# Graph network on 6250 nodes: neighbour means, edge messages, normalised rows

A Trainium2 kernel in raw Bass, and a series of changes to it. Each change is traced through the code, then its result is given.

The kernel turns edges into count matrices. For each group of 8 destination nodes it gathers a window of 384 edge codes, compares their lanes and codes with `iota_code` to make `lane_hot` and `code_hot`, and multiplies these into `cnt_ps`. The scalar engine moves the counts into `A_sb`, and the tensor engine multiplies node features by them, over 14 superblocks of 448 nodes, for a first and a second layer. A last phase gathers rows of `p_d` for each group of 1024 edges, forms messages, adds them into `acc` and writes the normalised rows. Each engine runs its own program, and semaphores such as `hot_ready`, `counts_moved`, `h2_ready` and `x2_ready` order the shared buffers.

## The inputs

The reference program's inputs, by name, type and shape:

~~~text
x: float32 [6250, 64]
src: int32 [206250]
dst: int32 [206250]
edge_attr_64: float32 [206250, 64]
L0_gnn_W_l1: float32 [64, 128]
L0_gnn_b_l1: float32 [128]
L0_gnn_W_r1: float32 [64, 128]
L0_gnn_W_l2: float32 [128, 128]
L0_gnn_b_l2: float32 [128]
L0_gnn_W_r2: float32 [128, 128]
L0_gnn_W_out: float32 [128, 64]
L0_gnn_b_out: float32 [64]
L1_gnn_u: float32 [256, 64]
L1_gnn_W1a: float32 [128, 64]
L1_gnn_b1a: float32 [64]
L1_gnn_W1b: float32 [64, 64]
L1_gnn_b1b: float32 [64]
L1_gnn_W2a: float32 [192, 64]
L1_gnn_b2a: float32 [64]
L1_gnn_W2b: float32 [64, 64]
L1_gnn_b2b: float32 [64]
~~~

## The kernel

This version passes the check below. Parts that the changes do not touch are left out, as marked.

~~~python
from contextlib import ExitStack
import math
import concourse.bass as bass
from concourse import mybir
F32 = mybir.dt.float32
BF16 = mybir.dt.bfloat16
FP16 = mybir.dt.float16
I32 = mybir.dt.int32
I16 = mybir.dt.int16
ALU = mybir.AluOpType
ACT = mybir.ActivationFunctionType
AX_X = mybir.AxisListType.X
P = 128
N = 6250
E = 206250
F = 64
H = 128
EPS = 1e-5
ALPHA = 1.6732632423543772848170429916717
SCALE = 1.0507009873554804934193349852946
LN_ALPHA = math.log(ALPHA)
SRC_BLOCKS = -(-N // P)
GROUP = 8
CODES = SRC_BLOCKS * GROUP
CHUNKS = 3
ROW = 32
WROWS = CHUNKS * P // ROW
EPP = 51 * ROW
TROWS = P * EPP // ROW
NO_NODE = 20000
SB_GROUPS = 56
SBN = SB_GROUPS * GROUP
NSB = 14
PAIRS = NSB // 2
BODIES = 7
BG = SB_GROUPS // BODIES
BH = SRC_BLOCKS // BODIES
SLOTS = 4
CH = 112
NCH = SBN // CH
NPAD = NSB * SBN
EG = 1024
EJ = EG // P
NEG = -(-E // EG)
ETAIL = E - (NEG - 1) * EG
WIN = 64
assert NPAD >= N and SRC_BLOCKS == BODIES * BH and NCH * CH == SBN
def build(nc, x, src, dst, edge_attr, Wl1, bl1, Wr1, Wl2, bl2, Wr2, Wout, bout,
          u, W1a, b1a, W1b, b1b, W2a, b2a, W2b, b2b, out, PH=9):
    def dram(name, shape, dt):
        return nc.dram_tensor(name, shape, dt, kind="Internal").ap()
# ... lines 52 to 57 left out
    with ExitStack() as ctx:
        def sb(name, shape, dt):
            return ctx.enter_context(nc.sbuf_tensor(name, shape, dt))
        def sem(name):
            return ctx.enter_context(nc.semaphore(name))
        def bank(name, shape, dt=F32):
            return ctx.enter_context(nc.psum_tensor(name, shape, dt))
# ... lines 65 to 135 left out
        def over(at, n, dt):
            return A_raw[:, at // 2:(at + n * 4) // 2].bitcast(dt)
# ... lines 138 to 148 left out
        def edge_buf(n, parts=P):
            w = A_raw[0:parts, 2 * at[0]:2 * (at[0] + n)].bitcast(F32)
            at[0] += n
            return w
        NB = 3
# ... lines 154 to 232 left out
        def Asb(half):
            return A_sb[:, half, :].rearrange("p (b n) -> p b n", n=SBN)
        def by_node(t, m):
            return t[bass.ds(m * SBN, SBN), :].rearrange("(c q) f -> q c f", q=CH)
        LAST = (NSB - 1) * SBN
        LCH = (N - LAST) // CH
        LREST = N - LAST - LCH * CH
        @block.sync
        def _(sp):
# ... lines 242 to 270 left out
            def store_h(m, half):
                sp.wait_ge(h_split, m + 1)
                sp.dma_start(by_node(h1_d, m), hs[:, :, :]).then_inc(h_stored, 16)
                for part in range(3):
                    sp.dma_start(by_node(hp_d[part], m), hpart[:, part, :, :]).then_inc(h_stored, 16)
            def superblock(s, half, layer):
                if layer:
                    if not isinstance(s, int):
                        sp.wait_ge(xT_ready, s - 3)
                    sp.dma_start(xm[:, half, :, :], by_node(x, s - 2)).then_inc(xm_in[half], 16)
                sp.wait_ge(counts_moved, (s + 1) * SB_GROUPS + 2)
                sp.dma_start(A_d[bass.ds(s, 1), :, :].rearrange("a p n -> (a p) n"), A_sb[:, half, :]).then_inc(A_stored[half], 16)
                if layer:
                    store_h(s - 2, half)
# ... lines 285 to 291 left out
            sp.wait_ge(xT_ready, NSB - 3)
            sp.dma_start(xm[:, 0, :, :], by_node(x, NSB - 2)).then_inc(xm_in[0], 16)
            sp.wait_ge(xT_ready, NSB - 2)
            def last_rows(rows, done):
                sp.dma_start(rows[:, 0:LCH, :], x[LAST:LAST + LCH * CH, :].rearrange("(c q) f -> q c f", q=CH)).then_inc(done, 16)
                sp.dma_start(rows[0:LREST, LCH, :], x[LAST + LCH * CH:N, :]).then_inc(done, 16)
# ... lines 298 to 315 left out
            sp.dma_start(A_sb[:, 0, :], A_d[0]).then_inc(A_in[0], 16)
            for part in range(3):
                sp.dma_start(Hsb[:, part], hp_d[part, 0:SRC_BLOCKS * P, :].rearrange("(b p) f -> p b f", p=P)).then_inc(parts_in, 16)
            sp.dma_start(A_sb[:, 1, :], A_d[1]).then_inc(A_in[1], 16)
            def load_hx(m, half):
                sp.dma_start(h1m[half][:, :, :], by_node(h1_d, m)).then_inc(hx_in[half], 16)
                sp.dma_start(xm[:, half, :, :], by_node(x, m)).then_inc(hx_in[half], 16)
            load_hx(0, 0)
            def superblock2(s, half):
                sp.wait_ge(agg2_ready, s)
                if not (isinstance(s, int) and s == NSB - 1):
                    sp.dma_start(A_sb[:, 1 - half, :], A_d[bass.ds(s + 1, 1), :, :].rearrange("a p n -> (a p) n")).then_inc(A_in[1 - half], 16)
                    sp.wait_ge(x2_ready, s + 1)
                    load_hx(s, half)
                else:
                    sp.wait_ge(x2_ready, NSB)
                    sp.dma_start(h1m[1][:, :, :], by_node(h1_d, NSB - 1)).then_inc(hx_in[1], 16)
                    last_rows(xm[:, 1], hx_in[1])
                sp.wait_ge(p_ready, s)
                sp.dma_start(by_node(p_d, s - 1), pc[:, :, :]).then_inc(p_stored, 16)
            with sp.Fori(0, PAIRS - 1) as j:
                superblock2(j * 2 + 1, 1)
                superblock2(j * 2 + 2, 0)
            superblock2(NSB - 1, 1)
            sp.wait_ge(p_ready, NSB)
            sp.dma_start(by_node(p_d, NSB - 1), pc[:, :, :]).then_inc(p_stored, 16)
            sp.wait_ge(agg2_ready, NSB)
            def load_attr(g, k):
                sp.dma_start(attr[k], edge_attr[bass.ds(g * EG, EG), :].rearrange("(p j) f -> p (j f)", p=P)).then_inc(attr_in[k], 16)
            for k in range(NB):
                load_attr(k, k)
            with sp.Fori(1, gE // NB) as r:
                for k in range(NB):
                    sp.wait_ge(attr_turned, r * NB + (k - NB + 1))
                    load_attr(r * NB + k, k)
            sp.wait_ge(attr_turned, gE - NB + 1)
            te = gE * EG
            sp.dma_start(attr[0][0:ETAIL // EJ, :], edge_attr[te:te + ETAIL // EJ * EJ, :].rearrange("(p j) f -> p (j f)", j=EJ)).then_inc(attr_in[0], 16)
            sp.dma_start(attr[0][ETAIL // EJ:ETAIL // EJ + 1, 0:ETAIL % EJ * F], edge_attr[te + ETAIL // EJ * EJ:E, :].rearrange("(p j) f -> p (j f)", p=1)).then_inc(attr_in[0], 16)
            with sp.Fori(0, NSB - 1) as m:
                sp.wait_ge(row_made, m + 1)
                sp.dma_start(by_node(out, m), yv[:, :, :]).then_inc(row_stored, 16)
            sp.wait_ge(row_made, NSB)
            sp.dma_start(out[LAST:LAST + LCH * CH, :].rearrange("(c q) f -> q c f", q=CH), yv[:, 0:LCH, :]).then_inc(row_stored, 16)
            sp.dma_start(out[LAST + LCH * CH:N, :], yv[0:LREST, LCH, :]).then_inc(row_stored, 16)
            sp.wait_ge(row_stored, 16 * (NSB + 1))
        @block.gpsimd
        def _(pool):
            pool.memset(src_i, 0).then_inc(pads_set, 1)
            pool.memset(dst_i, NO_NODE).then_inc(pads_set, 1)
            pool.memset(x_rows, 0.0).then_inc(pads_set, 1)
            pool.memset(Wedge[:, :], 0.0).then_inc(pads_set, 1)
            pool.iota(iota_i[:, :], [[1, 512]], 0, 0).then_inc(iota_set, 1)
            pool.memset(ident[:, :], 0.0).then_inc(iota_set, 1)
            pool.memset(zrow[:, :], 0.0).then_inc(iota_set, 1)
# ... lines 371 to 377 left out
            pool.iota(thr[:, :], [[GROUP * P, 8]], 0, GROUP, allow_small_or_imprecise_dtypes=True).then_inc(iota_set, 1)
            pool.iota(code0[:, :], [[P, 8]], 0, 1, allow_small_or_imprecise_dtypes=True).then_inc(iota_set, 1)
            pool.memset(shift_b[:, :], -SCALE * ALPHA).then_inc(ones_set, 1)
            pool.memset(ln_alpha[:, :], LN_ALPHA).then_inc(ones_set, 1)
# ... lines 382 to 384 left out
            def gather_windows(n):
                pool.wait_ge(rows_ready, n + 1)
                pool.sem_inc(pool_at, 1)
                for j in range(WROWS):
                    pool.indirect_dma_start(
                        out=win[:, j, :], out_offset=None, in_=table,
                        in_offset=bass.IndirectOffsetOnAxis(ap=rows12[:, 0, j:j + 1], axis=0)).then_inc(win_in, 16)
# ... lines 392 to 419 left out
                split_h(pair * 2 - 1)
            pool.wait_ge(rows_ready, PAIRS + 1)
            pool.memset(src_e[:, NEG - 1, :], 0).then_inc(pads_set, 1)
            pool.memset(dst_e[:, NEG - 1, :], NO_NODE).then_inc(pads_set, 1)
            split_h(NSB - 2)
            split_h(NSB - 1)
            pool.wait_ge(hot_ready, NSB * SB_GROUPS)
            pool.wait_ge(groups_summed, NSB * SB_GROUPS + SLOTS)
            pool.wait_ge(win_turned, PAIRS + 1)
            with pool.Fori(0, NSB) as m:
                pool.wait_ge(x2_ready, m + 3)
                pool.sem_inc(pool_at, 1)
                pool.tensor_copy(x2all[:, bass.ds(m, 1), :, :].rearrange("p a c f -> p (a c) f"), x2c[:, :, :]).then_inc(x2_kept, 1)
            pool.wait_ge(agg2_ready, NSB)
            pool.memset(acc[:, :], 0.0).then_inc(acc_zero, 1)
            for k in range(NB):
                pool.memset(msg[k][:, :, F:F + 1], 1.0).then_inc(acc_zero, 1)
            pool.wait_ge(edges_in, 96)
            pool.wait_ge(p_stored, 16 * NSB)
            def gather(g, k):
                for j in range(EJ):
                    pool.indirect_dma_start(
                        out=gath[k][:, j * F:(j + 1) * F], out_offset=None, in_=p_d,
                        in_offset=bass.IndirectOffsetOnAxis(ap=src_cur[k][:, j:j + 1], axis=0)).then_inc(gath_in[k], 16)
            for k in range(NB):
                pool.wait_ge(idx_made, k + 1)
                gather(k, k)
            with pool.Fori(1, (NEG - 1) // NB) as r:
                for k in range(NB):
                    pool.wait_ge(z_made, r * NB + (k - NB + 1))
                    pool.wait_ge(idx_made, r * NB + (k + 1))
                    pool.sem_inc(pool_at, 1)
                    gather(r * NB + k, k)
            pool.wait_ge(z_made, NEG - NB)
            pool.wait_ge(idx_made, NEG)
            gather(NEG - 1, 0)
        @block.scalar
        def _(act):
            act.wait_ge(iota_set, 9)
            act.activation(iota_code[:, :, :], iota_i[:, 0:CODES].unsqueeze(2).to_broadcast([P, CODES, CHUNKS]), ACT.Copy, bias=1.0).then_inc(consts, 1)
            act.activation(iota_w[:, :], iota_i[:, 0:WIN], ACT.Copy).then_inc(consts, 1)
            act.wait_ge(x_in, 32)
            act.activation(X12[:, :, 0:F], x_rows.rearrange("p (b f) -> p b f", f=F), ACT.Copy).then_inc(x1_made, 1)
            def move_windows(n):
                act.wait_ge(win_turned, n + 1)
                act.sem_inc(act_at, 1)
                cols = bass.ds(n * P, P)
                act.activation(laneT[:, cols, :], t_ps[:, 0:CHUNKS * P].rearrange("p (k g) -> p g k", g=P), ACT.Copy).then_inc(win_moved, 1)
                act.activation(codeT[:, cols, :], t2_ps[:, 0:CHUNKS * P].rearrange("p (k g) -> p g k", g=P), ACT.Relu).then_inc(win_moved, 1)
            def move_xT(m):
                act.wait_ge(xT_ready, m + 1)
                act.activation(xTs[0:F, :], t_ps[0:F, 0:SBN], ACT.Copy).then_inc(xT_moved, 1)
            def move_agg(s, half):
                act.wait_ge(agg_ready, s + 1)
                act.activation(aggS[:, half, :], agg_ps[:, 0:SBN], ACT.Copy).then_inc(agg_moved, 1)
                act.activation(agg3S[:, half, :], agg3_ps[0:F + 1, 0:SBN], ACT.Copy).then_inc(agg_moved, 1)
            def superblock(s, half, mult=True, layer=True):
                dest = Asb(half)
                with act.Fori(0, BODIES) as b:
                    for k in range(BG):
                        act.wait_ge(groups_summed, (s * BODIES + b) * BG + (k + 1 + SLOTS))
                        act.sem_inc(act_at, 1)
                        act.activation(dest[:, :, bass.ds((b * BG + k) * GROUP, GROUP)],
                                       cnt_ps[k % 2][:, 0:CODES].rearrange("p (b j) -> p b j", j=GROUP),
                                       ACT.Copy).then_inc(counts_moved, 1)
                if mult:
                    move_agg(s - 1, 1 - half)
                if layer:
                    move_xT(s - 2)
            move_windows(0)
            superblock(0, 0, False, False)
            move_windows(1)
            superblock(1, 1, True, False)
            def pair_of(pair):
                act.wait_ge(A_stored[0], pair * 16)
                act.sem_inc(act_at, 1)
                superblock(pair * 2, 0)
                move_windows(pair + 1)
                act.wait_ge(A_stored[1], pair * 16)
                act.sem_inc(act_at, 1)
                superblock(pair * 2 + 1, 1)
# ... lines 501 to 505 left out
            act.wait_ge(wt_turned, 1)
            act.activation(WbT[:, 0:F], t_ps[0:F, 0:F], ACT.Copy, scale=SCALE).then_inc(wt_moved, 1)
            def layer2(m, s=None):
                act.wait_ge(hT_turned, m + 1)
                act.activation(hTs[:, :], t_ps[:, 0:SBN], ACT.Copy).then_inc(hT_moved, 1)
                act.wait_ge(h2_turned, m + 1)
                act.activation(h2T, t2_ps[:, 0:SBN], ACT.Copy).then_inc(h2_moved, 1)
                act.wait_ge(var_ready, m + 1)
                act.activation(st[:, 3, :], st[:, 2, :], ACT.Sqrt, bias=eps_t[0:CH, 0:1], scale=1.0 / F).then_inc(std_ready, 1)
                act.wait_ge(x2_turned, m + 1)
                act.activation(x2T, cnt_ps[1][0:F, 0:SBN], ACT.Copy).then_inc(x2_moved, 1)
                if s is not None:
                    move_agg2(s)
            def move_agg2(s):
                act.wait_ge(agg2_ready, s + 1)
                act.activation(g2S, agg_ps[:, 0:SBN], ACT.Copy).then_inc(agg2_moved, 1)
            move_agg2(0)
            with act.Fori(1, NSB) as s:
                layer2(s - 1, s)
            layer2(NSB - 1)
            def indices(g, k):
                act.activation(src_cur[k][:, :], src_e[:, bass.ds(g, 1), :].rearrange("p a j -> p (a j)"), ACT.Copy).then_inc(idx_made, 1)
            def edge_group(g, k, ahead=True):
                act.wait_ge(attr_turned, g + 1)
                act.activation(attrT[k], t_ps[:, 0:EJ * F], ACT.Copy).then_inc(attr_moved, 1)
                act.wait_ge(z_made, g + 1)
                act.activation(ex, zs, ACT.Exp, bias=ln_alpha[:, 0:1]).then_inc(selu_act, 1)
                act.activation(rl, zs, ACT.Relu).then_inc(selu_act, 1)
                if ahead:
                    indices(g + NB, k)
# ... lines 536 to 546 left out
            def copy_sums(m, half):
                act.activation(accS[half], acc[:, bass.ds(m * SBN, SBN)], ACT.Copy).then_inc(accS_moved, 1)
            def first_half(m):
                act.wait_ge(zq_made, m + 1)
                act.activation(ex4, yv4, ACT.Exp, bias=ln_alpha[0:CH, 0:1]).then_inc(selu4, 1)
                act.activation(rl4, yv4, ACT.Relu).then_inc(selu4, 1)
            def second_half(m):
                act.wait_ge(msg4_turned, m + 1)
                act.activation(x2T, t_ps[0:F, 0:SBN], ACT.Copy).then_inc(msg4_moved, 1)
                act.wait_ge(var4, m + 1)
                act.activation(st[:, 3, :], st[:, 2, :], ACT.Sqrt, bias=eps_t[0:CH, 0:1], scale=1.0 / F).then_inc(std4, 1)
            copy_sums(0, 0)
            first_half(0)
            with act.Fori(0, NSB - 1) as m:
# ... lines 561 to 563 left out
                act.wait_ge(msg4_turned, m + 1)
                act.activation(x2T, t_ps[0:F, 0:SBN], ACT.Copy).then_inc(msg4_moved, 1)
                first_half(m + 1)
                act.wait_ge(var4, m + 1)
                act.activation(st[:, 3, :], st[:, 2, :], ACT.Sqrt, bias=eps_t[0:CH, 0:1], scale=1.0 / F).then_inc(std4, 1)
            second_half(NSB - 1)
        @block.tensor
        def _(pe):
# ... lines 572 to 574 left out
            def turn_windows(n):
                pe.wait_ge(rel_ready, (n + 1) * 2)
                if not isinstance(n, int) or n > 0:
                    pe.wait_ge(win_moved, n * 2)
                for k in range(CHUNKS):
                    pe.transpose(t_ps[:, k * P:(k + 1) * P], rel[:, 0, k * P:(k + 1) * P], ident[:, :])
                for k in range(CHUNKS):
                    ins = pe.transpose(t2_ps[:, k * P:(k + 1) * P], rel[:, 1, k * P:(k + 1) * P], ident[:, :])
                ins.then_inc(win_turned, 1)
            def open_agg(s):
                if not isinstance(s, int) or s > 0:
                    pe.wait_ge(agg_moved, s * 2)
                pe.matmul(agg_ps[:, 0:SBN], zrow[:, 0:P], zrow[:, 0:SBN], start=True, stop=False, skip_group_check=True)
                pe.matmul(agg3_ps[:, 0:SBN], zrow[:, 0:P], zrow[:, 0:SBN], start=True, stop=False, skip_group_check=True)
# ... lines 589 to 610 left out
            def superblock(s, half, build=True, mult=True, with_layer=True):
                if mult:
                    open_agg(s - 1)
                    pe.wait_ge(counts_moved, s * SB_GROUPS + 2)
                    pe.sem_inc(pe_at, 1)
                with pe.Fori(0, BODIES) as b:
                    for k in range(BG):
                        if build:
                            G = (s * BODIES + b) * BG + (k + 1)
                            pe.wait_ge(hot_ready, G)
                            pe.wait_ge(counts_moved, G)
                            for c in range(CHUNKS):
                                ins = pe.matmul(cnt_ps[k % 2][:, 0:CODES], lane_hot[:, k % SLOTS, :, c],
                                                code_hot[:, k % SLOTS, :, c], start=(c == 0), stop=(c == CHUNKS - 1))
                            ins.then_inc(groups_summed, 1)
                        if mult and k < BH:
                            rhs = Asb(1 - half)[:, bass.ds(b * BH + k, 1), :].rearrange("p a n -> p (a n)")
                            l1 = X12[:, bass.ds(b * BH + k, 1), :].rearrange("p a n -> p (a n)")
                            l2 = X3[:, bass.ds(b * BH + k, 1), :].rearrange("p a n -> p (a n)")
                            pe.matmul(agg_ps[:, 0:SBN], l1, rhs, start=False, stop=True, skip_group_check=True)
                            pe.matmul(agg3_ps[0:F + 1, 0:SBN], l2, rhs, start=False, stop=True, skip_group_check=True)
                if mult:
                    pe.matmul(agg3_ps[0:F + 1, 0:SBN], zrow[:, 0:F + 1], zrow[:, 0:SBN], start=False, stop=True, skip_group_check=True).then_inc(agg_ready, 1)
                if with_layer:
                    layer(s - 2, half)
# ... lines 636 to 658 left out
            pe.wait_ge(wts_made, 2)
            pe.matmul(t2_ps[0:F + 1, 2 * F:3 * F], WbT[:, :], W2am[:, :], start=True, stop=True, skip_group_check=True).then_inc(wts_ready, 1)
            pe.wait_ge(wts_made, 5)
            def sums2(s, half, m=None):
                if not isinstance(s, int) or s > 0:
                    pe.wait_ge(agg2_moved, s)
# ... lines 665 to 669 left out
                for b in range(BODIES):
                    for blk in range(b * BH, (b + 1) * BH):
                        for part in range(3):
                            ins = pe.matmul(agg_ps[:, 0:SBN], Hsb[:, part, blk, :], Asb(half)[:, blk, :], start=False,
                                            stop=(part == 2), skip_group_check=True)
                    if b == BODIES - 1:
                        ins.then_inc(agg2_ready, 1)
                    if m is not None:
                        layer2(m, b, 1 - half)
            def layer2(m, b, half):
                chunks = [slice(c * CH, (c + 1) * CH) for c in range(NCH)]
                if b == 0:
                    pe.wait_ge(hx_in[half], (m // 2 + 1) * 32 + (16 if m == NSB - 1 else 0) if isinstance(m, int) else (m - half) * 16 + 32)
                    for c in range(NCH):
                        ins = pe.transpose(t_ps[:, chunks[c]], h1m[half][:, c, :], ident[0:CH, 0:CH])
                    ins.then_inc(hT_turned, 1)
                    pe.wait_ge(agg2_moved, m + 1)
                    for c in range(NCH):
                        ins = pe.matmul(u_ps[0:CH, c * H:(c + 1) * H], g2S[:, chunks[c]], Wl2s[:, :], start=True, stop=True)
                    ins.then_inc(u2_ready, 1)
                if b == 1:
                    pe.wait_ge(hT_moved, m + 1)
                    for c in range(NCH):
                        ins = pe.matmul(v_ps[0:CH, c * H:(c + 1) * H], hTs[:, chunks[c]], Wr2s[:, :], start=True, stop=True)
                    ins.then_inc(v2_ready, 1)
                if b == 2:
                    pe.wait_ge(h2_ready, m + 1)
                    for c in range(NCH):
                        ins = pe.transpose(t2_ps[:, chunks[c]], hs[:, c, :], ident[0:CH, 0:CH])
                    ins.then_inc(h2_turned, 1)
                if b == 3:
                    pe.wait_ge(h2_moved, m + 1)
                    for c in range(NCH):
                        ins = pe.matmul(cnt_ps[0][0:CH, c * F:(c + 1) * F], h2T[:, chunks[c]], Wouts[:, :], start=True, stop=True)
                    ins.then_inc(o_ready, 1)
                if b == 5:
                    pe.wait_ge(x2_ready, m + 3)
                    pe.sem_inc(pe_at, 1)
                    for c in range(NCH):
                        ins = pe.transpose(cnt_ps[1][0:F, chunks[c]], x2c[:, c, :], ident[0:CH, 0:CH])
                    ins.then_inc(x2_turned, 1)
                if b == 6:
                    pe.wait_ge(x2_moved, m + 1)
                    for c in range(NCH):
                        ins = pe.matmul(agg3_ps[0:CH, c * 2 * F:(c + 1) * 2 * F], x2T[:, chunks[c]], Wxx[:, :], start=True, stop=True)
                    ins.then_inc(pq_ready, 1)
            pe.wait_ge(parts_in, 48)
            sums2(0, 0)
            with pe.Fori(0, PAIRS - 1) as j:
                sums2(j * 2 + 1, 1, j * 2)
                sums2(j * 2 + 2, 0, j * 2 + 1)
            sums2(NSB - 1, 1, NSB - 2)
            for b in range(BODIES):
                layer2(NSB - 1, b, 1)
            pe.wait_ge(base_made, 1)
            pe.matmul(t2_ps[:, 0:NEG], ones_r[:, :], base_f[:, :], start=True, stop=True).then_inc(bases_ready, 1)
            def edge_group(g, k, z_ps, s_ps, first=False):
                if isinstance(g, int):
# ... lines 728 to 754 left out
            def sums_times(m):
                pe.wait_ge(accS_moved, m + 1)
                for c in range(NCH):
                    ins = pe.matmul(u_ps[0:CH, c * F:(c + 1) * F], accS[0][:, chunks[c]], Wc[:, :], start=True, stop=True)
                ins.then_inc(m_ready, 1)
            def turn_msg(m):
                pe.wait_ge(msg4_made, m + 1)
                pe.sem_inc(pe_at, 1)
                for c in range(NCH):
                    ins = pe.transpose(t_ps[0:F, chunks[c]], msg4[:, c * F:(c + 1) * F], ident[0:CH, 0:CH])
                ins.then_inc(msg4_turned, 1)
            def last_product(m):
                pe.wait_ge(msg4_moved, m + 1)
                for c in range(NCH):
                    ins = pe.matmul(v_ps[0:CH, c * F:(c + 1) * F], x2T[:, chunks[c]], W2bs[:, :], start=True, stop=True)
                ins.then_inc(y_ready, 1)
# ... lines 771 to 778 left out
        def _(dve):
            n0 = [0]
            def step(ins):
                n0[0] += 1
                ins.then_inc(dve0, 1)
                dve.wait_ge(dve0, n0[0])
            dve.sem_inc(x2_ready, 2)
            dve.wait_ge(dst_in, 32)
            dve.tensor_copy(f16, dst_i.rearrange("p (r c) -> p r c", c=ROW)[:, :, 0]).then_inc(firsts_made, 1)
            dve.tensor_scalar(grp_i, dst_i, 3, None, ALU.arith_shift_right).then_inc(dve0, 1)
            dve.tensor_scalar(pos_i, dst_i, GROUP - 1, None, ALU.bitwise_and).then_inc(dve0, 1)
            dve.wait_ge(src_in, 32)
            dve.tensor_scalar(lane_i, src_i, P - 1, None, ALU.bitwise_and).then_inc(dve0, 1)
            dve.tensor_scalar(blk_i, src_i, 7, None, ALU.arith_shift_right).then_inc(dve0, 1)
            n0[0] = 4
            dve.wait_ge(dve0, 4)
            step(dve.scalar_tensor_tensor(code_a, grp_i, float(CODES), pos_i, ALU.mult, ALU.add))
            r3 = lambda ap: ap.rearrange("p (r c) -> p r c", c=ROW)
            dve.scalar_tensor_tensor(comb[:, :, ROW:2 * ROW], r3(blk_i), float(GROUP), r3(code_a), ALU.mult, ALU.add).then_inc(dve0, 1)
            dve.tensor_copy(comb[:, :, 0:ROW], r3(lane_i)).then_inc(dve0, 1)
            n0[0] += 2
            dve.wait_ge(dve0, n0[0])
            dve.sem_inc(table_made, 1)
            def find_windows(n, first=False):
                dve.tensor_scalar(junk, firsts, thr[:, bass.ds(n, 1)], None, ALU.is_lt, ALU.add,
                                  accum_out=below[:, bass.ds(n, 1)]).then_inc(win_dve, 1)
                dve.wait_ge(win_dve, n * 3 + 1)
                dve.tensor_scalar(start[:, bass.ds(n, 1)], below[:, bass.ds(n, 1)], -1.0, 0.0, ALU.add, ALU.max).then_inc(win_dve, 1)
                dve.wait_ge(win_dve, n * 3 + 2)
                if not first:
                    dve.wait_ge(win_in, n * (16 * WROWS))
                dve.tensor_scalar(rows12[:, 0, :], iota_w[:, 0:WROWS], start[:, bass.ds(n, 1)], None, ALU.add).then_inc(rows_ready, 1)
            def rel_windows(n):
                dve.wait_ge(win_in, (n + 1) * (16 * WROWS))
                dve.tensor_scalar(start[:, bass.ds(n, 1)], code0[:, bass.ds(n, 1)], float(CODES), -1.0, ALU.mult, ALU.add).then_inc(win_dve, 1)
                dve.wait_ge(win_dve, n * 3 + 3)
                r4 = rel.rearrange("p a (r c) -> p a r c", c=ROW)
                dve.tensor_scalar(r4[:, 0], win[:, :, 0:ROW], 1.0, None, ALU.add).then_inc(rel_ready, 1)
                dve.tensor_scalar(r4[:, 1], win[:, :, ROW:2 * ROW], start[:, bass.ds(n, 1)], 2040.0, ALU.subtract, ALU.min).then_inc(rel_ready, 1)
            def superblock(s, with_layer=True):
                with dve.Fori(0, BODIES) as b:
                    for k in range(BG):
                        g = s * SB_GROUPS + b * BG + k
                        dve.wait_ge(groups_summed, g + 1)
                        dve.tensor_tensor(lane_hot[:, k % SLOTS], iota_code[:, 0:P, :],
                                          laneT[:, bass.ds(g, 1), :].to_broadcast([P, P, CHUNKS]), ALU.is_equal)
                        dve.tensor_tensor(code_hot[:, k % SLOTS], iota_code[:, :, :],
                                          codeT[:, bass.ds(g, 1), :].to_broadcast([P, CODES, CHUNKS]), ALU.is_equal).then_inc(hot_ready, 1)
                if with_layer:
                    layer(s - 2)
            def grid(ap, f):
                return ap[0:CH, 0:NCH * f].rearrange("p (c f) -> p c f", f=f)
            def wide(ap, f):
                return ap.unsqueeze(2).to_broadcast([CH, NCH, f])
            def every(ap, f):
                return ap.unsqueeze(1).to_broadcast([CH, NCH, f])
            def layer(m):
                i = [0]
                def link(ins):
                    i[0] += 1
                    ins.then_inc(layer_dve, 1)
                    dve.wait_ge(layer_dve, m * 6 + i[0])
                dve.wait_ge(uv_ready, m + 1)
                link(dve.tensor_scalar(ctmp[:, :], t_ps[0:CH, SBN:SBN + NCH], 1.0, None, ALU.max))
                link(dve.reciprocal(inv_c[:, :], ctmp[:, :]))
                link(dve.tensor_tensor(inv[:, bass.ds(m, 1), :].rearrange("p a c -> p (a c)"), inv_c[:, :], zero_c[:, :], ALU.add))
# ... lines 845 to 847 left out
                if not isinstance(m, int) or m > 0:
                    dve.wait_ge(h_stored, m * 64)
                dve.tensor_scalar(hs[:, :, :], ht[:, :, :], 0.0, None, ALU.max).then_inc(h_ready, 1)
            dve.wait_ge(iota_set, 9)
            dve.wait_ge(firsts_in, 16)
            dve.wait_ge(consts, 2)
            step(dve.memset(zero_c[:, :], 0.0))
            find_windows(0, True)
# ... lines 856 to 863 left out
            find_windows(1)
            dve.wait_ge(win_moved, 2)
            superblock(0, False)
            rel_windows(1)
            dve.wait_ge(win_moved, 4)
            superblock(1, False)
            with dve.Fori(1, PAIRS) as pair:
                find_windows(pair + 1)
                superblock(pair * 2)
                rel_windows(pair + 1)
                dve.wait_ge(win_moved, pair * 2 + 4)
                dve.sem_inc(dve_at, 1)
                superblock(pair * 2 + 1)
            layer(NSB - 2)
            layer(NSB - 1)
            dve.wait_ge(w2_in, 16 * 18)
            dve.tensor_scalar(u0b[:, :], shift_b[:, :], 0.0, u0[:, 0:1], ALU.mult, ALU.add).then_inc(wts_made, 1)
            dve.wait_ge(wt_turned, 1)
            dve.tensor_tensor(WbT[:, F:F + 1], v_ps[0:F, 0:1], b1bcol[:, :], ALU.add).then_inc(wts_made, 1)
            dve.wait_ge(wts_ready, 1)
            dve.tensor_tensor(c2[:, :], t2_ps[0:CH, 0:F], b2as[:, :], ALU.add).then_inc(wts_made, 1)
            dve.tensor_copy(Wc[:, :], t2_ps[0:F + 1, 2 * F:3 * F]).then_inc(wts_made, 1)
            dve.tensor_scalar(W2bs[:, :], W2bs[:, :], SCALE, None, ALU.mult).then_inc(wts_made, 1)
            step(dve.tensor_tensor(b2bs[:, :], t2_ps[0:CH, F:2 * F], b2bs[:, :], ALU.add))
            def normalise(link, to, var, std, m):
                link(dve.tensor_reduce(st[:, 0, :], yv[:, :, :], AX_X, ALU.add))
                link(dve.tensor_scalar(st[:, 1, :], st[:, 0, :], -1.0 / F, None, ALU.mult))
                link(dve.tensor_tensor(yd[:, :, :], yv[:, :, :], wide(st[:, 1, :], F), ALU.add))
                link(dve.tensor_tensor(yv[:, :, :], yd[:, :, :], yd[:, :, :], ALU.mult))
                dve.tensor_reduce(st[:, 2, :], yv[:, :, :], AX_X, ALU.add).then_inc(var, 1)
                dve.wait_ge(std, m + 1)
                link(dve.reciprocal(st[:, 0, :], st[:, 3, :]))
            def layer2(m, half):
                i = [0]
                def link(ins):
                    i[0] += 1
                    ins.then_inc(dve2, 1)
                    dve.wait_ge(dve2, m * 11 + i[0])
# ... lines 902 to 906 left out
                link(dve.tensor_tensor(ht[:, :, :], ht[:, :, :], hv[:, :, :], ALU.add))
                dve.tensor_scalar(hs[:, :, :], ht[:, :, :], 0.0, None, ALU.max).then_inc(h2_ready, 1)
                dve.wait_ge(o_ready, m + 1)
                link(dve.tensor_tensor(yd[:, :, :], grid(cnt_ps[0], F), every(bouts[:, :], F), ALU.add))
                link(dve.tensor_tensor(yv[:, :, :], yd[:, :, :], xm[:, half, :, :], ALU.add))
                normalise(link, None, var_ready, std_ready, m)
                if not isinstance(m, int) or m > 0:
                    dve.wait_ge(x2_kept, m)
                dve.tensor_tensor(x2c[:, :, :], yd[:, :, :], wide(st[:, 0, :], F), ALU.mult).then_inc(x2_ready, 1)
                dve.wait_ge(pq_ready, m + 1)
                pq = grid(agg3_ps, 2 * F)
# ... lines 918 to 920 left out
                dve.tensor_tensor(pc[:, :, :], pq[:, :, 0:F], every(b1as[:, :], F), ALU.add).then_inc(p_ready, 1)
            dve.wait_ge(hx_in[0], 32)
            layer2(0, 0)
            with dve.Fori(0, PAIRS - 1) as j:
                dve.wait_ge(hx_in[1], j * 32 + 32)
                layer2(j * 2 + 1, 1)
                dve.wait_ge(hx_in[0], j * 32 + 64)
                layer2(j * 2 + 2, 0)
            dve.wait_ge(hx_in[1], 32 * PAIRS + 16)
            layer2(NSB - 1, 1)
            dve.wait_ge(base_in, 32)
            dve.wait_ge(edges_in, 96)
            dve.tensor_copy(base_f[:, :], base_i[:, :]).then_inc(base_made, 1)
            dve.wait_ge(bases_ready, 1)
            dve.tensor_tensor(drel, dst_e, t2_ps[:, 0:NEG].unsqueeze(2).to_broadcast([P, NEG, EJ]), ALU.subtract).then_inc(drel_made, 1)
            dve.wait_ge(drel_made, 1)
            dve.wait_ge(acc_zero, 1 + NB)
            def edge_group(g, k, z_ps, last=None, r=None, first=False):
                dve.wait_ge(gath_in[k], (g // NB + 1) * (16 * EJ) if isinstance(g, int) else r * (16 * EJ) + 16 * EJ)
                dve.wait_ge(z_ready, g + 1)
# ... lines 941 to 951 left out
                e3, r3 = (b.rearrange("p (j f) -> p j f", f=F) for b in (ex, rl))
                dve.scalar_tensor_tensor(msg[k][:, :, 0:F], e3, ALPHA, r3, ALU.min, ALU.add).then_inc(msg_made, 1)
            def add_sums(g, s_ps, first=False):
                dve.wait_ge(seg_ready, g + 1)
                if not first:
                    dve.wait_ge(acc_added, g)
                base = dve.value_load(base_i[0:1, bass.ds(g, 1)], min_val=0, max_val=N - 1)
                win_acc = acc[:, bass.ds(base, WIN)]
                dve.tensor_tensor(win_acc, win_acc, s_ps[0:F + 1, 0:WIN], ALU.add).then_inc(acc_added, 1)
# ... lines 961 to 969 left out
            def link4(m, i):
                def link(ins):
                    i[0] += 1
                    ins.then_inc(dve4, 1)
                    dve.wait_ge(dve4, m * 7 + i[0])
                return link
            def first_half(m):
                dve.wait_ge(m_ready, m + 1)
                dve.sem_inc(dve_at, 1)
                dve.tensor_tensor(zm4.rearrange("p (c f) -> p c f", f=F), grid(u_ps, F), wide(inv[:, bass.ds(m, 1), :].rearrange("p a c -> p (a c)"), F), ALU.mult).then_inc(zm_made, 1)
                dve.wait_ge(zm_made, m + 1)
                dve.tensor_tensor(yv4.rearrange("p (c f) -> p c f", f=F), zm4.rearrange("p (c f) -> p c f", f=F), q2all[:, bass.ds(m, 1), :, :].rearrange("p a c f -> p (a c) f"), ALU.add).then_inc(zq_made, 1)
            def make_msg(m):
                dve.wait_ge(selu4, m * 2 + 2)
                dve.scalar_tensor_tensor(msg4, ex4, ALPHA, rl4, ALU.min, ALU.add).then_inc(msg4_made, 1)
            def second_half(m):
                link = link4(m, [0])
                dve.wait_ge(y_ready, m + 1)
                link(dve.tensor_tensor(yd[:, :, :], grid(v_ps, F), every(b2bs[:, :], F), ALU.add))
                if not isinstance(m, int) or m > 0:
                    dve.wait_ge(row_stored, m * 16)
                link(dve.tensor_tensor(yv[:, :, :], yd[:, :, :], x2all[:, bass.ds(m, 1), :, :].rearrange("p a c f -> p (a c) f"), ALU.add))
                normalise(link, None, var4, std4, m)
                dve.tensor_tensor(yv[:, :, :], yd[:, :, :], wide(st[:, 0, :], F), ALU.mult).then_inc(row_made, 1)
            first_half(0)
            make_msg(0)
# ... lines 996 to 1000 left out
_INS = ['x', 'src', 'dst', 'edge_attr_64', 'L0_gnn_W_l1', 'L0_gnn_b_l1', 'L0_gnn_W_r1', 'L0_gnn_W_l2', 'L0_gnn_b_l2',
        'L0_gnn_W_r2', 'L0_gnn_W_out', 'L0_gnn_b_out', 'L1_gnn_u', 'L1_gnn_W1a', 'L1_gnn_b1a', 'L1_gnn_W1b',
        'L1_gnn_b1b', 'L1_gnn_W2a', 'L1_gnn_b2a', 'L1_gnn_W2b', 'L1_gnn_b2b']
def kernel(**inputs):
# ... lines 1005 to 1010 left out
    for name in _INS:
        a = _np.ascontiguousarray(inputs[name])
        arrays[f"in_{name}_dram"] = a
        args.append(nc.dram_tensor(f"in_{name}_dram", a.shape, _mybir.dt.from_np(a.dtype), kind="ExternalInput").ap())
    out = nc.dram_tensor("out_0_dram", (N, F), F32, kind="ExternalOutput").ap()
# ... lines 1016 to 1019 left out
~~~

## The check

Each version is built for the chip and then run in the instruction-level simulator with its race detector on. The run must end, and the outputs must be finite and agree with the reference within bounds. A version can fail by a data race (a PSUM bank conflict among them), a semaphore race, a deadlock, NaN or inf, wrong values, a read of memory that it has not written, or a refusal by the build. The simulator fills memory that was never written with NaN and refuses most reads of bytes that still belong to an earlier tile.

## Change 1, to the kernel above

~~~diff
--- before.py
+++ after.py
@@ -456,7 +456,7 @@
         @block.scalar
         def _(act):
             act.wait_ge(iota_set, 9)
-            act.activation(iota_code[:, :, :], iota_i[:, 0:CODES].unsqueeze(2).to_broadcast([P, CODES, CHUNKS]), ACT.Copy, bias=1.0).then_inc(consts, 1)
+            act.activation(iota_code[:, :, :], iota_i[:, 0:CODES].unsqueeze(2).to_broadcast([P, CODES, CHUNKS]), ACT.Copy).then_inc(consts, 1)
             act.activation(iota_w[:, :], iota_i[:, 0:WIN], ACT.Copy).then_inc(consts, 1)
             act.wait_ge(x_in, 32)
             act.activation(X12[:, :, 0:F], x_rows.rearrange("p (b f) -> p b f", f=F), ACT.Copy).then_inc(x1_made, 1)
~~~

The change drops `bias=1.0` from the activation that fills `iota_code`, so its values start at 0, and leaves `rel_windows` and `move_windows` as they are. Two things are to be checked: whether the lanes and codes that `rel_windows` writes use the same origin as `iota_code`, and whether codes that `Relu` sets to 0 in `codeT` match no column of `code_hot`.

`iota_i` counts from 0, so `iota_code` now holds 0 to 391. `rel_windows` still adds 1.0 to every lane, giving 1 to 128, and subtracts a `start` of `code0` times `CODES` minus 1, so a group's own codes are 1 to 392. `lane_hot` compares with `iota_code[:, 0:P, :]`, which is 0 to 127. Source lane L is therefore marked in column L + 1, and lane 127, stored as 128, in no column. `code_hot` marks code c in column c + 1, and code 391 in none. The origins differ by one.

A window starts in the last row whose first destination lies below the group, so it holds edges of earlier groups. Their codes are 0 or less, and `Relu` stores 0. Column 0 of `code_hot` now stands for 0, so each such edge whose lane is not 127 counts for block 0, position 0.

The counts pass through `cnt_ps` into `A_sb`, which both layers multiply. In group 781 only positions 0 and 1 are nodes: position 0 loses its own edges to position 1 and receives edges of earlier groups. The aggregates, and so the output, are wrong.

Verdict: it gives wrong values.

Result: the version gave wrong values.

~~~text
output 0 (6250, 64): relative error 1.332e-01 (under 2e-2 is asked for); farthest at (6248, 30): -1.0743769407272339 for 0.7533133029937744
~~~

## Change 2, to the kernel above

~~~diff
--- before.py
+++ after.py
@@ -465,7 +465,7 @@
                 act.sem_inc(act_at, 1)
                 cols = bass.ds(n * P, P)
                 act.activation(laneT[:, cols, :], t_ps[:, 0:CHUNKS * P].rearrange("p (k g) -> p g k", g=P), ACT.Copy).then_inc(win_moved, 1)
-                act.activation(codeT[:, cols, :], t2_ps[:, 0:CHUNKS * P].rearrange("p (k g) -> p g k", g=P), ACT.Relu).then_inc(win_moved, 1)
+                act.activation(codeT[:, cols, :], t2_ps[:, 0:CHUNKS * P].rearrange("p (k g) -> p g k", g=P), ACT.Copy).then_inc(win_moved, 1)
             def move_xT(m):
                 act.wait_ge(xT_ready, m + 1)
                 act.activation(xTs[0:F, :], t_ps[0:F, 0:SBN], ACT.Copy).then_inc(xT_moved, 1)
~~~

The change replaces `Relu` with `Copy` in the activation that moves codes from `t2_ps` into `codeT`, so negative codes are no longer set to 0. Two things are to be checked: whether a negative code in `codeT` equals no value of `iota_code` in the `code_hot` comparison, and whether the dtype of `codeT` holds every negative code without wrapping or rounding into 1 to `CODES`.

`iota_code` is `iota_i` plus 1.0, so it holds 1 to 392. `rel_windows` makes a group's own codes 1 to 392, larger ones at most 2040, and codes of earlier groups 0 or less. `Relu` stored the last kind as 0; `Copy` stores them as they are. Neither 0 nor a negative number is among 1 to 392, so the `ALU.is_equal` row in `code_hot` is all zeros either way, and such an edge adds nothing to `cnt_ps`.

`superblock` reads `codeT` for g up to 13 * 56 + 6 * 8 + 7 = 783, so later columns are never compared. `find_windows` starts a window in the last row whose first destination is below the group, so only that row's 32 edges can be earlier. Group 781 seen from group 783 gives -783 to -392. The dtypes named at the head, `F32`, `BF16`, `FP16`, `I32` and `I16`, are all signed. Rounding to a float keeps the sign, and passing -32768 would need 32 edges to span more than 80 groups, where `E / N` is 33 edges per node. Negative codes stay negative, and the counts are unchanged.

Verdict: it passes the check.

Result: the version passed the check.

## Change 3, to the kernel above

~~~diff
--- before.py
+++ after.py
@@ -692,12 +692,12 @@
                     for c in range(NCH):
                         ins = pe.matmul(v_ps[0:CH, c * H:(c + 1) * H], hTs[:, chunks[c]], Wr2s[:, :], start=True, stop=True)
                     ins.then_inc(v2_ready, 1)
-                if b == 2:
+                if b == 3:
                     pe.wait_ge(h2_ready, m + 1)
                     for c in range(NCH):
                         ins = pe.transpose(t2_ps[:, chunks[c]], hs[:, c, :], ident[0:CH, 0:CH])
                     ins.then_inc(h2_turned, 1)
-                if b == 3:
+                if b == 4:
                     pe.wait_ge(h2_moved, m + 1)
                     for c in range(NCH):
                         ins = pe.matmul(cnt_ps[0][0:CH, c * F:(c + 1) * F], h2T[:, chunks[c]], Wouts[:, :], start=True, stop=True)
~~~

The change moves two steps of the tensor engine's `layer2`, the `hs` transposes and the `Wouts` product, one body later each, to `b == 3` and `b == 4`. Two things are to be checked: whether the waits on `h2_ready`, `h2_moved` and `x2_ready` can still all be met in the new order, and whether `t2_ps` and `cnt_ps[0]` have no conflicting access at the later positions.

On the tensor engine the order within `layer2` stays the same: `v2_ready` at `b == 1`, `h2_turned` at 3, `o_ready` at 4, `x2_turned` at 5, `pq_ready` at 6. Only the 21 products per body of `sums2` fall between different steps, and these products carry no wait of their own. The vector engine raises `h2_ready` before it waits for `o_ready`. The scalar engine raises `h2_moved` straight after `h2_turned`. `x2_ready` at m + 3 needs `o_ready` at m + 1, which is issued at body 4, ahead of the wait at body 5. Every wait looks back to an earlier step.

`t2_ps` is next written for m + 1 after `h2_ready` m + 2. The vector engine raises that after waiting for `o_ready` m + 1, which the tensor engine gave only after `h2_moved` m + 1, so the scalar read is over. The vector engine's read of `cnt_ps[0]` is completed by `link` before that same `h2_ready`. In the second layer `agg_ps` and `t2_ps` use 448 floats, 1792 bytes, and `cnt_ps[0]` 256 floats, 1024 bytes. The kernel declares each of its eight PSUM tensors `[P, 512]` in `F32`, 2 KiB a partition, and the Trainium skill's page on PSUM gives 8 banks of 2 KiB, so each tensor fills a bank and no two of them share one.

Verdict: it passes the check.

Result: the version passed the check.
